# A change to a kernel

A Trainium2 kernel in raw Bass. Each change is traced through the code before it is run; then its result is given, and at the end why.

## The inputs

From the reference program:

~~~python
kernel_name = 'mk_decoder_postln_d1_seqx_r4_ecc4c3'
~~~

The reference program's inputs, by name, type and shape:

~~~text
x: float32 [32, 256, 256]
ctx_1024: float32 [32, 120, 256]
fside_1xSxS2_0: float32 [1, 256, 120]
L0_attn_Wq: float32 [256, 256]
L0_attn_Wk: float32 [16, 256]
L0_attn_Wv: float32 [16, 256]
L0_xattn_W1: float32 [256, 256]
L0_xattn_b1: float32 [256]
L0_xattn_W2: float32 [256, 256]
L0_xattn_b2: float32 [256]
L0_ffn_Wg: float32 [8, 256]
L0_ffn_W1: float32 [8, 1024, 256]
L0_ffn_b1: float32 [8, 1024]
L0_ffn_Wo: float32 [256, 512]
L0_ffn_bo: float32 [256]
~~~

## The kernel

This version passes the check below. Parts that the changes do not touch are left out, as marked.

~~~python
from contextlib import ExitStack
import numpy as np
import concourse.bass as bass
from concourse import mybir
F32 = mybir.dt.float32
BF16 = mybir.dt.bfloat16
F32R = mybir.dt.float32r
U32 = mybir.dt.uint32
ALU = mybir.AluOpType
ACT = mybir.ActivationFunctionType
AX = mybir.AxisListType
P = 128
EPS = 1e-5
# ... lines 14 to 17 left out
class Step:
    def __init__(self, j, r):
        self.j, self.r = j, r
    def back(self, k):
        return Step(self.j, self.r - k)
    @property
    def fixed(self):
        return isinstance(self.j, int)
    @property
    def n(self):
        return 4 * self.j + self.r
    @property
    def half(self):
        return 2 * self.j + self.r // 2
    @property
    def s2(self):
        return self.r % 2
    @property
    def s4(self):
        return self.r % 4
def attention(nc, ctx, io, dram):
    B, S, D = io["x"].shape
# ... lines 40 to 43 left out
    QC = S // P
    E = io["wg_t"].shape[1]
# ... lines 46 to 48 left out
    GROUP = 4 * SC
    NGROUP = B // 4
    STRIDE = dram["stride"]
    def sb(name, shape, dt=F32):
        return ctx.enter_context(nc.sbuf_tensor(name, shape, dt))
    def ps(name, shape, dt=F32):
        return ctx.enter_context(nc.psum_tensor(name, shape, dt))
    def sem(name):
        return ctx.enter_context(nc.semaphore(name))
    qstack = sb("qstack", [P, 4, NH, S], BF16)
    with (nc.sbuf_tensor("w1", [P, DC, D], F32) as w1, nc.sbuf_tensor("w2t", [P, DC, D], F32) as w2t,
          nc.sbuf_tensor("wc", [P, DC, D], F32) as wc, nc.sbuf_tensor("gram", [P, DC, D], F32) as gram,
          nc.sbuf_tensor("ctx_t", [P, DC, 2, GROUP], F32) as ctx_t):
# ... lines 62 to 69 left out
    ident = sb("ident", [P, P])
    ident_b = sb("ident_b", [P, P], BF16)
    neg_half = sb("neg_half", [P, QC])
    neg_one = sb("neg_one", [P, QC])
    eps_c = sb("eps_c", [P, QC])
# ... lines 75 to 111 left out
    csum = sb("csum", [P, 2, QC])
    crec = sb("crec", [P, 2, QC])
    cprob_t = sb("cprob_t", [SC, 2, S])
# ... lines 115 to 117 left out
    mv2 = sb("mv2", [P, 2, QC, 2])
    vare2 = sb("vare2", [P, 2, QC])
# ... lines 120 to 126 stand in the diff
    top = sb("top", [P, 2, QC, 8])
    topi = sb("topi", [P, 2, QC, 8], U32)
    topf = sb("topf", [P, 2, QC, 2])
    gneg = sb("gneg", [P, 2, QC])
    gexp = sb("gexp", [P, 2, QC, E])
# ... lines 132 to 136 left out
    before = sb("before", [P, P], BF16)
# ... lines 138 to 142 left out
    base = dram["base"]
# ... lines 144 to 163 left out
    sm = {n: sem(n) for n in names}
    def wait(eng, name, value):
        if isinstance(value, int) and value <= 0:
            return
        eng.wait_ge(sm[name], value)
    def done(b, per=1, k=None):
        k = per if k is None else k
        return per * b.n + k
    def active(b):
        return not b.fixed or 0 <= b.n < B
    def clamp(b):
        return Step(0, B - 1) if b.fixed and b.n >= B else b
    def pipeline(eng, step):
        for r in range(8):
            step(Step(0, r))
        with eng.Fori(2, B // 4) as j:
            for r in range(4):
                step(Step(j, r))
        for r in range(7):
            step(Step(B // 4, r))
# ... lines 184 to 191 left out
    block = ctx.enter_context(nc.Block())
    @block.sync
    def _(sp):
# ... lines 195 to 197 left out
        for k in range(KROWS // DK):
            sp.dma_start(wk[:, :, k * DK:(k + 1) * DK],
                         io["wk_t"].rearrange("(c p) o -> p c o", p=P)).then_inc(sm["projections_loaded"], 16)
# ... lines 201 to 210 left out
        def load_experts(t):
            H2 = dram["b1"].shape[1] // E
            if t.n == B + 1:
                sp.dma_start(dram["bo"][:, :], io["bo"].unsqueeze(0).to_broadcast([P, D])
                             ).then_inc(dram["biases_loaded"], 16)
                for e in range(E):
                    sp.dma_start(dram["b1"][:, e * H2:(e + 1) * H2], io["f1_b"][e].unsqueeze(0).to_broadcast([P, H2])
                                 ).then_inc(dram["biases_loaded"], 16)
            if t.n == B + 3:
                wait(sp, "pv_done", 4 * B)
                wait(sp, "exp_done", UNITS * B)
                for e in range(E):
                    sp.dma_start(dram["w1_raw"][:, :, e * H2:(e + 1) * H2],
                                 io["f1_t"][e].rearrange("(c p) h -> p c h", p=P)
                                 ).then_inc(dram["w1_loaded"][e], 16)
        def load_xt(b):
            if active(b):
                wait(sp, "kv_projected", done(b.back(2)))
                sp.dma_start(xt[:, b.s2], io["x_t"][bass.ds(b.n, 1)].rearrange("o (c p) s -> p (o c) s", p=P)
                             ).then_inc(sm[f"xt_loaded{b.s2}"], 16)
        def step(t):
# ... lines 232 to 242 stand in the diff
                wait(sp, "y1_ready", done(b.back(2)))
                sp.dma_start(xres[:, b.s2], io["x"][bass.ds(b.n, 1)].rearrange("o (c p) d -> p (o c) d", p=P)
                             ).then_inc(sm[f"xres_loaded{b.s2}"], 16)
            b = t.back(4)
            if active(b):
                wait(sp, "cross_out", done(b.back(2)))
                sp.dma_start(ctxv[:, b.s2], io["context"][bass.ds(b.n, 1)].rearrange("o k d -> (o k) d")
                             ).then_inc(sm[f"ctxv_loaded{b.s2}"], 16)
            b = t.back(2)
            if active(b):
                wait(sp, "m_copied", done(b))
                sp.dma_start(qstack[KROWS:KROWS + MROWS, b.s4], mrows[:, b.s2]).then_inc(sm[f"m_stacked{b.s2}"], 16)
            b = t
            if active(b):
                wait(sp, "q1_cast", done(b))
                wait(sp, "q_split", done(b, 2))
                sp.dma_start(dram["q"][b.s2].rearrange("t (c p) s -> p t c s", p=P), qpart[:, b.s2]
                             ).then_inc(sm["q_stored"], 16)
                wait(sp, "q_stored", done(b, 16))
                wait(sp, "scored", done(b.back(4), UNITS))
                for i, part in enumerate(QPART):
                    sp.dma_start(qstack[i * DK:(i + 1) * DK, b.s4],
                                 dram["q"][b.s2, part].rearrange("(h d) s -> d h s", d=DK)
                                 ).then_inc(sm[f"q_stacked{b.s2}"], 16)
            if t.fixed:
                load_experts(t)
        pipeline(sp, step)
        for s in range(2):
            sp.wait_ge(sm[f"x2_stored{s}"], 16 * (B // 2))
    @block.gpsimd
    def _(pool):
        pool.memset(ident[:, :], 0.0).then_inc(sm["pool_chain"], 1)
        pool.memset(neg_half[:, :], -0.5)
        pool.memset(neg_one[:, :], -1.0)
        pool.memset(eps_c[:, :], EPS)
        pool.memset(all_ones[:, :], 1.0)
        pool.memset(before[:, :], 1.0)
# ... lines 280 to 286 stand in the diff
        pool.iota(iota_e[:, :, :], pattern=[[0, QC], [1, E]], base=0, channel_multiplier=0,
                  allow_small_or_imprecise_dtypes=True)
# ... lines 289 to 291 left out
        pool.affine_select(out=ident[:, :], in_=ident[:, :], compare_op=ALU.not_equal, fill=1.0, base=0,
                           pattern=[[-1, P]], channel_multiplier=1).then_inc(sm["pool_chain"], 1)
        pool.wait_ge(sm["pool_chain"], 3)
        pool.affine_select(out=before[:, :], in_=before[:, :], compare_op=ALU.is_gt, fill=0.0, base=0,
                           pattern=[[1, P]], channel_multiplier=-1)
        pool.tensor_copy(ident_b[:, :], ident[:, :]).then_inc(sm["consts_made"], 1)
        def rstd(b, var, mv, vare, nmean, out, shift, ready):
            wait(pool, var, done(b))
            pool.tensor_tensor(vare[:, b.s2], mv[:, b.s2, :, 1], eps_c[:, :], ALU.add)
            pool.tensor_tensor(nmean[:, b.s2], mv[:, b.s2, :, 0], neg_one[:, :], ALU.mult).then_inc(sm[ready], 1)
            wait(pool, ready, 3 * b.n + 1)
            pool.tensor_tensor(out[:, b.s2], vare[:, b.s2], neg_half[:, :], ALU.pow).then_inc(sm[ready], 1)
            wait(pool, ready, 3 * b.n + 2)
            pool.tensor_tensor(shift[:, b.s2], nmean[:, b.s2], out[:, b.s2], ALU.mult).then_inc(sm[ready], 1)
        def step(t):
            b7, b6, b4 = t.back(7), t.back(6), t.back(4)
            if active(b6):
                rstd(b6, "var2_ready", mv2, vare2, nmean2, rstd2, shift2, "rstd2_ready")
            if active(t):
                wait(pool, "q_rest", done(t))
                wait(pool, "q_stored", done(t.back(2), 16))
                pool.tensor_tensor(qpart[:, t.s2, 1], qrest[:, t.s2], one_c[:, :].unsqueeze(2).to_broadcast([P, DC, S]),
                                   ALU.mult).then_inc(sm["q_split"], 1)
                wait(pool, "slots_ready", done(b7))
                wait(pool, "q_split", 2 * t.n + 1)
                pool.tensor_tensor(qpart[:, t.s2, 2], qrest[:, t.s2], qpart[:, t.s2, 1], ALU.subtract
                                   ).then_inc(sm["q_split"], 1)
            if active(b7):
                if not active(t):
                    wait(pool, "slots_ready", done(b7))
                for c in range(QC):
                    for k in range(2):
                        pool.indirect_dma_start(
                            out=dram["lists"], out_offset=bass.IndirectOffsetOnAxis(
                                ap=slots[:, b7.s2, 2 * c + k:2 * c + k + 1], axis=0),
                            in_=x2[:, b7.s2, c, :], in_offset=None).then_inc(sm[f"dispatched{b7.s2}"], 16)
            if active(b4):
                wait(pool, "att_normed", done(b4, 2))
                wait(pool, f"xres_loaded{b4.s2}", 16 * b4.half + 16)
                pool.tensor_tensor(y1[:, b4.s2], att[:, b4.s2], xres[:, b4.s2], ALU.add).then_inc(sm["y1_ready"], 1)
                rstd(b4, "var1_ready", mv1, vare1, nmean1, rstd1, shift1, "rstd1_ready")
# ... lines 333 to 336 left out
    def _(pe):
# ... lines 338 to 409 left out
        def step(t):
            b1, b2, b3, b4, b5, b6 = (t.back(k) for k in range(1, 7))
# ... lines 412 to 530 left out
    def _(act):
        copy = nc.scalar.copy
# ... lines 533 to 560 left out
        def step(t):
            b2, b3, b4, b5, b6 = (t.back(k) for k in range(2, 7))
            for u in range(UNITS):
# ... lines 564 to 592 left out
                if u == 7 and active(b5):
# ... lines 594 to 596 left out
                    for c in range(QC):
                        last = nc.scalar.activation(cprob[:, b5.s2, c, :], cscore[:, b5.s2, c, :], ACT.Exp,
                                                    bias=cnegmax[:, b5.s2, c:c + 1],
# ... lines 600 to 605 left out
                if u == 11 and active(b6):
                    wait(act, "gate_max", done(b6))
                    wait(act, "comb_ready", done(b6.back(2)))
                    for c in range(QC):
                        nc.scalar.activation(gexp[:, b6.s2, c, :], logits[:, b6.s2, c, :], ACT.Exp,
                                             bias=gneg[:, b6.s2, c:c + 1], accum_out=gsum[:, b6.s2, c:c + 1])
                        last = nc.scalar.activation(gtop[:, b6.s2, c, :], top[:, b6.s2, c, 0:2], ACT.Exp,
                                                    bias=gneg[:, b6.s2, c:c + 1])
# ... lines 614 to 638 left out
    def _(dve):
# ... lines 640 to 654 left out
        def stats(y, out, b, name):
# ... lines 656 to 689 left out
        def step(t):
            b1, b2, b4, b5, b6, b7 = (t.back(k) for k in (1, 2, 4, 5, 6, 7))
            gate = lambda k: dve.wait_ge(sm["gate_link"], done(b6, 7, k))
            for u in range(UNITS):
# ... lines 694 to 785 left out
                if u == 12 and active(b6):
                    wait(dve, "gate_exp", done(b6))
                    v.scalar_tensor_tensor(gden[:, b6.s2], gsum[:, b6.s2], GATE_EPS, gtop[:, b6.s2, :, 0], ALU.mult,
                                           ALU.add).then_inc(sm["gate_link"], 1)
# ... lines 790 to 799 left out
                if u == 13 and active(b5):
                    wait(dve, "cross_exp", done(b5))
                    v.reciprocal(crec[:, b5.s2], csum[:, b5.s2]).then_inc(sm["crec_ready"], 1)
# ... lines 803 to 805 left out
                if u == 14 and active(b5):
                    wait(dve, "crec_ready", done(b5))
                    wait(dve, "cross_out", done(b5))
                    for c in range(QC):
                        last = v.scalar_tensor_tensor(y2[:, b5.s2, c, :], psA[:, c * D:(c + 1) * D],
                                                      crec[:, b5.s2, c:c + 1], x1[:, b5.s2, c, :], ALU.mult, ALU.add)
                    last.then_inc(sm["y2_ready"], 1)
            if t.fixed and t.n == 0:
                copy_vectors()
            for g in context_group(t, UNITS):
                copy_keybias(g)
            if active(b6):
# ... lines 818 to 828 stand in the diff
                now, then = base[:, b6.s2, :], base[:, 1 - b6.s2, :]
                v.tensor_tensor(place[:, b6.s2], count[:, 0:QC, :], now.unsqueeze(1).to_broadcast([P, QC, E]), ALU.add)
                v.tensor_tensor(then, count[:, QC, :], now, ALU.add).then_inc(sm["slot_link"], 1)
# ... lines 832 to 852 stand in the diff
    wo_lo = sb("wo_lo", [P, HC, D], F32R)
    cnt = sb("cnt", [P, E])
# ... lines 855 to 859 left out
    number = sb("number", [P, TILES])
    past = sb("past", [P, TILES])
    rowf = sb("rowf", [P, TILES])
    expf = sb("expf", [P, TILES])
    row_tab = sb("row_tab", [P, TILES], I32)
# ... lines 865 to 897 stand in the diff
            return
# ... lines 899 to 914 stand in the diff
        eng.wait_ge(sm["w1_rounded"], e + 1)
# ... lines 916 to 972 stand in the diff
        pe.wait_ge(sm["consts_made2"], 2)
        pe.wait_ge(sm["tables_ready"], 2)
# ... lines 975 to 977 left out
        def product(out, hi, lo, w_hi, w_lo, chunks, columns, lo_ready):
            for k in range(chunks):
                part = slice(k * P, (k + 1) * P)
                mm(out, hi[:, part], w_hi[:, k, columns], start=k == 0, stop=False)
                mm(out, hi[:, part], w_lo[:, k, columns], start=False, stop=False)
            lo_ready()
            for k in range(chunks):
                last = mm(out, lo[:, k * P:(k + 1) * P], w_hi[:, k, columns], start=False, stop=k == chunks - 1)
            return last
        def load_expert(i):
            return pe.value_load(exp_tab[0:1, bass.ds(i.n, 1)], min_val=0, max_val=E - 1)
        ahead = []
        def step(t):
# ... lines 991 to 1028 stand in the diff
        act.wait_ge(sm["wo_loaded"], 16)
        copy(wo_hi[:, :, :], wo_raw[:, :, :]).then_inc(sm["wo_rounded"], 1)
        for e in range(E):
# ... lines 1032 to 1053 stand in the diff
        links = 0
        def link(ins):
            nonlocal links
# ... lines 1057 to 1059 left out
        dve.wait_ge(sm["consts_made2"], 2)
        last = base[:, 0, :]
        link(v.tensor_scalar(pad_place[:, :], last, partition[:, :], None, ALU.add))
        v.tensor_copy(pad_rows[:, :], pad_place[:, :]).then_inc(sm["pad_rows_ready"], 1)
# ... lines 1064 to 1068 left out
        for e in range(1, E):
            link(v.tensor_tensor(upto[:, e:e + 1], upto[:, e - 1:e], ntile[:, e:e + 1], ALU.add))
        link(v.tensor_scalar(skip[:, :], ntile[:, :], -float(P), float(STRIDE), ALU.mult, ALU.add))
        link(v.tensor_scalar(rowf[:, :], number[:, :], float(P), None, ALU.mult))
        link(v.memset(expf[:, :], 0.0))
        for e in range(E):
# ... lines 1075 to 1081 stand in the diff
        v.tensor_tensor(wo_lo[:, :, :], wo_raw[:, :, :], wo_hi[:, :, :].bitcast(F32), ALU.subtract
                        ).then_inc(sm["wo_split"], 1)
        for e in range(E):
            if e not in POOL_SPLITS:
                split_w1(v, dve, e, "w1_split")
        dve.wait_ge(sm["w1_split"], E - len(POOL_SPLITS))
# ... lines 1088 to 1224 stand in the diff
    H2 = io["f1_b"].shape[1]
    T = B * S
    stride = T + P
# ... lines 1228 to 1235 stand in the diff
            "biases_loaded": ctx.enter_context(nc.semaphore("biases_loaded")),
            "w1_loaded": [ctx.enter_context(nc.semaphore(f"w1_loaded{e}")) for e in range(E)],
            "stride": stride,
            "out": out,
# ... lines 1240 to 1246 stand in the diff
    from concourse import bacc
    from concourse.bass_utils import run_bass_kernel_spmd
    a = {k: np.asarray(v) for k, v in inputs.items()}
    D = a["x"].shape[2]
# ... lines 1251 to 1270 left out
    arrays, io = {}, {}
    for name, array in laid.items():
        array = np.ascontiguousarray(array)
        arrays[f"in_{name}"] = array
        io[name] = nc.dram_tensor(f"in_{name}", array.shape, mybir.dt.from_np(array.dtype), kind="ExternalInput").ap()
    out = nc.dram_tensor("out", a["x"].shape, F32, kind="ExternalOutput").ap()
    decoder_layer(nc, io, out)
    result = run_bass_kernel_spmd(nc, [arrays], core_ids=[0])
    return result.results[0]["out"]
~~~

## The check

Each version is built for the chip and then run in the instruction-level simulator with its race detector on. The run must end, and the outputs must be finite and agree with the reference within bounds. A version can fail by a data race, a semaphore race, a deadlock, NaN or inf, wrong values, a read of memory that it has not written, or a refusal by the build. The simulator fills memory that was never written with NaN and refuses most reads of bytes that still belong to an earlier tile.

## Change 1, to the kernel above

~~~diff
--- before.py
+++ after.py
@@ -120,7 +120,7 @@
     nmean2 = sb("nmean2", [P, 2, QC])
     rstd2 = sb("rstd2", [P, 2, QC])
     shift2 = sb("shift2", [P, 2, QC])
-    ROW = D + E + 1
+    ROW = D + E + 2
     x2 = sb("x2", [P, 2, QC, ROW])
     x2t = sb("x2t", [P, 2, DC, S])
     logits = sb("logits", [P, 2, QC, E])
@@ -232,11 +232,11 @@
             load_xt(t)
             if t.fixed and t.n == 0:
                 load_setup()
-            b = t.back(6)
+            b = t.back(7)
             if active(b):
-                wait(sp, "x2_ready", done(b))
-                rows = dram["sum"][0:B * S, :].rearrange("(b s) d -> b s d", s=S)[bass.ds(b.n, 1)]
-                sp.dma_start(rows.rearrange("o (c p) d -> p (o c) d", p=P), x2[:, b.s2, :, 0:D]
+                wait(sp, "comb_ready", done(b))
+                rows = dram["sum"].rearrange("(b s) d -> b s d", s=S)[bass.ds(b.n, 1)]
+                sp.dma_start(rows.rearrange("o (c p) d -> p (o c) d", p=P), x2[:, b.s2, :, 0:D + E]
                              ).then_inc(sm[f"x2_stored{b.s2}"], 16)
             b = t.back(3)
             if active(b):
@@ -280,7 +280,7 @@
         pool.iota(base[:, 0, :], pattern=[[STRIDE, E]], base=0, channel_multiplier=0,
                   allow_small_or_imprecise_dtypes=True)
         for s in range(2):
-            pool.iota(x2[:, s, :, D + E], pattern=[[P, QC]], base=s * S, channel_multiplier=1,
+            pool.iota(x2[:, s, :, D + E], pattern=[[2 * P, QC]], base=2 * s * S, channel_multiplier=2,
                       allow_small_or_imprecise_dtypes=True)
         pool.memset(one_c[:, :], 1.0)
         pool.memset(ones_row[:, :], 1.0)
@@ -818,11 +818,11 @@
                 gate(7)
                 wait(dve, "hot_ready", done(b6))
                 for c in range(QC):
-                    last = v.scalar_tensor_tensor(x2[:, b6.s2, c, D:D + E], gexp[:, b6.s2, c, :],
+                    v.scalar_tensor_tensor(x2[:, b6.s2, c, D:D + E], gexp[:, b6.s2, c, :],
                                                   gden[:, b6.s2, c:c + 1], hotsum[:, b6.s2, c, :], ALU.mult, ALU.mult)
-                last.then_inc(sm["comb_ready"], 1)
+                v.tensor_copy(x2[:, b6.s2, :, D + E + 1], topf[:, b6.s2, :, 0]).then_inc(sm["comb_ready"], 1)
                 if not b6.fixed or b6.n >= 2:
-                    v.tensor_scalar(x2[:, b6.s2, :, D + E], x2[:, b6.s2, :, D + E], float(2 * S), None, ALU.add)
+                    v.tensor_scalar(x2[:, b6.s2, :, D + E], x2[:, b6.s2, :, D + E], float(4 * S), None, ALU.add)
                 wait(dve, "counted", done(b6))
                 wait(dve, "slot_link", 3 * b6.n - 2)
                 count = psB[:, 0:3 * E].rearrange("p (c e) -> p c e", e=E)
@@ -832,21 +832,29 @@
         pipeline(dve, step)
 def experts(nc, ctx, io, dram):
     base = dram["base"]
-    T, D = dram["sum"].shape
-    T -= P
+    T = dram["sum"].shape[0]
+    D = io["x"].shape[2]
     E, _, H2 = io["f1_t"].shape
     H = H2 // 2
     DC, HC = D // P, H // P
-    ROW = D + E + 1
+    ROW = dram["lists"].shape[1]
+    ID, FIRST = D + E, D + E + 1
     STRIDE = dram["stride"]
     TILES = 2 * T // P + E
+    QC = 2
+    PAIRS = T // (QC * P)
     def sb(name, shape, dt=F32):
         return ctx.enter_context(nc.sbuf_tensor(name, shape, dt))
     def ps(name, shape, dt=F32):
         return ctx.enter_context(nc.psum_tensor(name, shape, dt))
     I32 = mybir.dt.int32
+    with (nc.sbuf_tensor("rows", [P, 4, QC, 2 * H], F32) as rows, nc.sbuf_tensor("row_sum", [P, 4, H], F32) as row_sum,
+          nc.sbuf_tensor("x2in", [P, 4, QC, D + E], F32) as x2in, nc.sbuf_tensor("y", [P, 4, QC, D], F32) as y):
+        pass
     w1_lo = sb("w1_lo", [P, DC, E * H2], F32R)
     ident = sb("ident2", [P, P])
+    with nc.sbuf_tensor("result", [P, 4, QC, D], F32) as result:
+        pass
     w1_hi = sb("w1_hi", [P, DC, E * H2], F32R)
     w1_raw, b1, bo = dram["w1_raw"], dram["b1"], dram["bo"]
     wo_hi = sb("wo_hi", [P, HC, D], F32R)
@@ -865,33 +873,45 @@
     exp_tab = sb("exp_tab", [P, TILES], I32)
     pad_place = sb("pad_place", [P, E])
     pad_rows = sb("pad_rows", [P, E], U32)
-    pad = sb("pad", [P, ROW])
     partition = sb("partition", [P, 1])
-    with nc.sbuf_tensor("wo_raw", [P, HC, D], F32) as wo_raw:
+    with nc.sbuf_tensor("wo_raw", [P, HC, D], F32) as wo_raw, nc.sbuf_tensor("pad", [P, 2 * E, ROW], F32) as pad:
         pass
     xe = sb("xe", [P, 4, ROW])
     hb = sb("hb", [P, 2, H])
-    g = sb("g", [P, 2, H])
+    g = sb("g", [P, 4, H])
     sig = sb("sig", [P, 2, H])
-    yb = sb("yb", [P, 2, D])
-    y = sb("y", [P, 2, D])
     xet_hi = sb("xet_hi", [P, 2, DC * P], F32R)
     xet_lo = sb("xet_lo", [P, 2, DC * P], F32R)
     gt_hi = sb("gt_hi", [P, 2, HC * P], F32R)
     gt_lo = sb("gt_lo", [P, 2, HC * P], F32R)
-    weight = sb("weight", [P, 4, 1])
-    token = sb("token", [P, 4], U32)
-    psX = ps("psX", [P, 512])
-    psG = ps("psG", [P, 512])
+    away = sb("away", [P, 4])
+    slot = sb("slot", [P, 4], U32)
+    csum = sb("csum2", [P, 2, QC])
+    stats = sb("stats3", [P, 4, QC, 6])
+    mv = sb("mv3", [P, 4, QC, 2])
+    vare = sb("vare3", [P, 4, QC])
+    rstd = sb("rstd3", [P, 4, QC])
+    nmean = sb("nmean3", [P, 4, QC])
+    shift = sb("shift3", [P, 4, QC])
+    neg_one = sb("neg_one3", [P, QC])
+    eps_c = sb("eps3", [P, QC])
+    neg_half = sb("neg_half3", [P, QC])
+    psX = ps("psX", [P, 2, 512])
     psHa = ps("psHa", [P, 2, 512])
     psHb = ps("psHb", [P, 2, 512])
-    psY = ps("psY", [P, 2, 512])
+    psG = psHa
+    psY = psHb
     names = ["wo_loaded", "w1_split_pool", "consts_made2", "pads_written", "table_link", "tables_ready", "pad_rows_ready",
              "xe_loaded0", "xe_loaded1", "xe_loaded2", "xe_loaded3",
-             "x_transposed", "b_product", "a_product", "g_transposed", "y_product",
+             "x_transposed", "b_product", "a_product",
              "w1_rounded", "w1_split", "wo_rounded", "wo_split",
-             "xet_rounded", "xet_split", "sig_ready", "gt_rounded", "gt_split",
-             "hb_ready", "ha_ready", "g_ready", "yb_ready", "y_ready", "token_ready", "summed"]
+             "xet_rounded", "xet_split", "sig_ready", "away_ready",
+             "hb_ready", "ha_ready", "g_ready", "g_stored0", "g_stored1", "g_stored2", "g_stored3",
+             "rows_loaded0", "rows_loaded1", "rows_loaded2", "rows_loaded3",
+             "x2_loaded0", "x2_loaded1", "x2_loaded2", "x2_loaded3",
+             "rows_added", "g_transposed", "gt_rounded", "gt_split", "y_product", "csum_ready", "x2_biased", "y_ready",
+             "stats3_ready", "var3_ready", "rstd3_ready", "normed",
+             "result_stored0", "result_stored1", "result_stored2", "result_stored3"]
     sm = {n: ctx.enter_context(nc.semaphore(n)) for n in names}
     def wait(eng, name, value):
         if isinstance(value, int) and value <= 0:
@@ -899,16 +919,26 @@
         eng.wait_ge(sm[name], value)
     def done(i, per=1):
         return per * (i.n + 1)
-    def active(i):
-        return not i.fixed or 0 <= i.n < TILES
+    def ring(i):
+        return 16 * (i.j + i.r // 4)
+    def active(i, count=TILES):
+        return not i.fixed or 0 <= i.n < count
     def pipeline(eng, step):
         for r in range(8):
             step(Step(0, r))
         with eng.Fori(2, TILES // 4) as j:
             for r in range(4):
                 step(Step(j, r))
+        for r in range(3):
+            step(Step(TILES // 4, r))
+    def pair_pipeline(eng, step):
+        for r in range(8):
+            step(Step(0, r))
+        with eng.Fori(2, PAIRS // 4) as j:
+            for r in range(4):
+                step(Step(j, r))
         for r in range(4):
-            step(Step(TILES // 4, r))
+            step(Step(PAIRS // 4, r))
     POOL_SPLITS = (1, 4, 6)
     def split_w1(ops, eng, e, name):
         part = slice(e * H2, (e + 1) * H2)
@@ -916,57 +946,99 @@
         ops.tensor_tensor(w1_lo[:, :, part], w1_raw[:, :, part], w1_hi[:, :, part].bitcast(F32), ALU.subtract
                           ).then_inc(sm[name], 1)
     block = ctx.enter_context(nc.Block())
+    stored_rows = dram["g_rows"][0:2 * T, :].rearrange("(b p c k) h -> b p c (k h)", p=P, c=QC, k=2)
+    x2_rows = dram["sum"].rearrange("(b p c) d -> b p c d", p=P, c=QC)
+    out = dram["out"].rearrange("b s d -> (b s) d").rearrange("(b p c) d -> b p c d", p=P, c=QC)
     @block.sync
     def _(sp):
         sp.dma_start(wo_raw[:, :, :], io["wo_t"].rearrange("(c p) d -> p c d", p=P)).then_inc(sm["wo_loaded"], 16)
         sp.wait_ge(sm["wo_split"], 1)
         sp.wait_ge(sm["tables_ready"], 2)
-        sp.wait_ge(sm["pads_written"], 16 * (E + 2))
+        sp.wait_ge(sm["pads_written"], 16 * (E + 1))
         def step(t):
             if active(t):
-                wait(sp, "y_ready", done(t.back(4)))
-                row = sp.value_load(row_tab[0:1, bass.ds(t.n, 1)], min_val=0, max_val=E * STRIDE)
+                wait(sp, "g_ready", done(t.back(4)))
+                row = sp.value_load(row_tab[0:1, bass.ds(t.n, 1)], min_val=0, max_val=E * STRIDE + (E - 1) * P)
                 sp.dma_start(xe[:, t.s4], dram["lists"][bass.ds(row, P), :]).then_inc(sm[f"xe_loaded{t.s4}"], 16)
         pipeline(sp, step)
+        sp.wait_ge(sm["a_product"], TILES)
+        def load_x2(t):
+            wait(sp, "y_ready", done(t.back(4), QC))
+            sp.dma_start(x2in[:, t.s4], x2_rows[bass.ds(t.n, 1)].rearrange("o p c d -> (o p) c d")
+                         ).then_inc(sm[f"x2_loaded{t.s4}"], 16)
+        def load_rows(t):
+            wait(sp, "rows_added", done(t.back(4), QC))
+            sp.dma_start(rows[:, t.s4], stored_rows[bass.ds(t.n, 1)].rearrange("o p c h -> (o p) c h")
+                         ).then_inc(sm[f"rows_loaded{t.s4}"], 16)
+        for n in range(4):
+            load_x2(Step(0, n))
+        for s in range(4):
+            sp.wait_ge(sm[f"g_stored{s}"], 16 * (TILES // 4))
+        def pair_step(t):
+            if active(t, PAIRS):
+                load_rows(t)
+                if not t.fixed or t.n >= 4:
+                    load_x2(t)
+        pair_pipeline(sp, pair_step)
     @block.gpsimd
     def _(pool):
         pool.memset(ident[:, :], 0.0)
-        pool.memset(pad[:, :], 0.0).then_inc(sm["consts_made2"], 1)
+        pool.memset(pad[:, :, :], 0.0).then_inc(sm["consts_made2"], 1)
         pool.iota(partition[:, :], pattern=[[0, 1]], base=0, channel_multiplier=1, allow_small_or_imprecise_dtypes=True)
         pool.iota(listbase[:, :], pattern=[[STRIDE, E]], base=0, channel_multiplier=0,
                   allow_small_or_imprecise_dtypes=True)
         pool.iota(number[:, :], pattern=[[1, TILES]], base=0, channel_multiplier=0, allow_small_or_imprecise_dtypes=True)
+        pool.memset(eps_c[:, :], EPS)
+        pool.memset(neg_one[:, :], -1.0)
+        pool.memset(neg_half[:, :], -0.5)
         pool.wait_ge(sm["consts_made2"], 1)
         pool.affine_select(out=ident[:, :], in_=ident[:, :], compare_op=ALU.not_equal, fill=1.0, base=0,
                            pattern=[[-1, P]], channel_multiplier=1)
-        pool.iota(pad[:, ROW - 1:ROW], pattern=[[0, 1]], base=T, channel_multiplier=1,
+        pool.iota(pad[:, :, ID], pattern=[[2 * P, 2 * E]], base=2 * T, channel_multiplier=2,
                   allow_small_or_imprecise_dtypes=True).then_inc(sm["consts_made2"], 1)
         pool.wait_ge(sm["consts_made2"], 2)
-        pool.dma_start(dram["lists"][E * STRIDE:E * STRIDE + P, :], pad[:, :]).then_inc(sm["pads_written"], 16)
-        pool.dma_start(dram["sum"][T:T + P, :], pad[:, 0:D]).then_inc(sm["pads_written"], 16)
+        pool.dma_start(dram["lists"][E * STRIDE:E * STRIDE + E * P, :].rearrange("(k p) r -> p k r", p=P), pad[:, E:, :]
+                       ).then_inc(sm["pads_written"], 16)
         pool.wait_ge(sm["pad_rows_ready"], 1)
         for e in range(E):
             pool.indirect_dma_start(out=dram["lists"], out_offset=bass.IndirectOffsetOnAxis(
-                ap=pad_rows[:, e:e + 1], axis=0), in_=pad[:, :], in_offset=None).then_inc(sm["pads_written"], 16)
+                ap=pad_rows[:, e:e + 1], axis=0), in_=pad[:, e, :], in_offset=None).then_inc(sm["pads_written"], 16)
         for e in POOL_SPLITS:
             split_w1(pool, pool, e, "w1_split_pool")
         def step(t):
-            i, o = t.back(2), t.back(3)
-            if active(i):
-                wait(pool, "y_ready", done(o))
-                wait(pool, "summed", 16 * o.n)
-                wait(pool, "yb_ready", done(i))
-                pool.tensor_tensor(y[:, i.s2], yb[:, i.s2], weight[:, i.s4].to_broadcast([P, D]), ALU.mult
-                                   ).then_inc(sm["y_ready"], 1)
+            o = t.back(2)
+            if active(t):
+                wait(pool, f"xe_loaded{t.s4}", ring(t) + 16)
+                wait(pool, "g_ready", done(o))
+                pool.tensor_tensor(away[:, t.s4:t.s4 + 1], xe[:, t.s4, FIRST:FIRST + 1],
+                                   expf[:, bass.ds(t.n, 1)], ALU.subtract).then_inc(sm["away_ready"], 1)
             if active(o):
-                if o.fixed and not active(i):
-                    wait(pool, "y_ready", done(o))
-                    wait(pool, "summed", 16 * o.n)
-                pool.indirect_dma_start(out=dram["sum"], out_offset=bass.IndirectOffsetOnAxis(
-                    ap=token[:, o.s4:o.s4 + 1], axis=0), in_=y[:, o.s2], in_offset=None, compute_op=ALU.add
-                    ).then_inc(sm["summed"], 16)
+                if not active(t):
+                    wait(pool, "g_ready", done(o))
+                pool.indirect_dma_start(out=dram["g_rows"], out_offset=bass.IndirectOffsetOnAxis(
+                    ap=slot[:, o.s4:o.s4 + 1], axis=0), in_=g[:, o.s4], in_offset=None
+                    ).then_inc(sm[f"g_stored{o.s4}"], 16)
         pipeline(pool, step)
-        pool.wait_ge(sm["summed"], 16 * TILES)
+        def pair_step(t):
+            if active(t, PAIRS):
+                wait(pool, f"rows_loaded{t.s4}", ring(t) + 16)
+                for c in range(QC):
+                    wait(pool, "g_transposed", QC * t.n + c - 3)
+                    pool.tensor_tensor(row_sum[:, t.s2 * QC + c], rows[:, t.s4, c, 0:H], rows[:, t.s4, c, H:2 * H], ALU.add
+                                       ).then_inc(sm["rows_added"], 1)
+            b = t.back(3)
+            if active(b, PAIRS):
+                wait(pool, "var3_ready", done(b))
+                wait(pool, "normed", done(b.back(4)))
+                pool.tensor_tensor(vare[:, b.s4], mv[:, b.s4, :, 1], eps_c[:, :], ALU.add)
+                pool.tensor_tensor(nmean[:, b.s4], mv[:, b.s4, :, 0], neg_one[:, :], ALU.mult
+                                   ).then_inc(sm["rstd3_ready"], 1)
+                wait(pool, "rstd3_ready", 3 * b.n + 1)
+                pool.tensor_tensor(rstd[:, b.s4], vare[:, b.s4], neg_half[:, :], ALU.pow).then_inc(sm["rstd3_ready"], 1)
+                wait(pool, "rstd3_ready", 3 * b.n + 2)
+                pool.tensor_tensor(shift[:, b.s4], nmean[:, b.s4], rstd[:, b.s4], ALU.mult
+                                   ).then_inc(sm["rstd3_ready"], 1)
+        pair_pipeline(pool, pair_step)
     @block.tensor
     def _(pe):
         mm = nc.tensor.matmul
@@ -991,38 +1063,44 @@
             i = t.back(1)
             if active(i):
                 e = ahead.pop() if ahead else load_expert(i)
-            i = t
-            if active(i):
-                wait(pe, f"xe_loaded{i.s4}", 16 * (i.j + i.r // 4) + 16)
-                wait(pe, "xet_split", done(i.back(1)))
+            if active(t):
+                wait(pe, f"xe_loaded{t.s4}", ring(t) + 16)
+                wait(pe, "xet_split", done(t.back(2)))
                 for k in range(DC):
-                    last = nc.tensor.transpose(psX[:, k * P:(k + 1) * P], xe[:, i.s4, k * P:(k + 1) * P], ident[:, :])
+                    last = nc.tensor.transpose(psX[:, t.s2, k * P:(k + 1) * P], xe[:, t.s4, k * P:(k + 1) * P],
+                                               ident[:, :])
                 last.then_inc(sm["x_transposed"], 1)
-            i = t.back(1)
             if active(i):
                 wait(pe, "xet_rounded", done(i))
                 wait(pe, "hb_ready", done(i.back(2)))
                 product(psHb[:, i.s2, :], xet_hi[:, i.s2], xet_lo[:, i.s2], w1_hi, w1_lo, DC, bass.ds(e * H2 + H, H),
                         lambda: wait(pe, "xet_split", done(i))).then_inc(sm["b_product"], 1)
-            o = t.back(2)
-            if active(o):
-                wait(pe, "g_ready", done(o))
-                wait(pe, "gt_split", done(o.back(1)))
-                for k in range(HC):
-                    last = nc.tensor.transpose(psG[:, k * P:(k + 1) * P], g[:, o.s2, k * P:(k + 1) * P], ident[:, :])
-                last.then_inc(sm["g_transposed"], 1)
-            if active(i):
                 wait(pe, "ha_ready", done(i.back(2)))
                 product(psHa[:, i.s2, :], xet_hi[:, i.s2], xet_lo[:, i.s2], w1_hi, w1_lo, DC, bass.ds(e * H2, H),
                         lambda: None).then_inc(sm["a_product"], 1)
             if active(i) and active(t) and t.r % 4 != 3:
                 ahead.append(load_expert(t))
-            if active(o):
-                wait(pe, "gt_rounded", done(o))
-                wait(pe, "yb_ready", done(o.back(2)))
-                product(psY[:, o.s2, 0:D], gt_hi[:, o.s2], gt_lo[:, o.s2], wo_hi, wo_lo, HC, slice(0, D),
-                        lambda: wait(pe, "gt_split", done(o))).then_inc(sm["y_product"], 1)
         pipeline(pe, step)
+        def combine(m, s, c):
+            wait(pe, "gt_rounded", m + 1)
+            wait(pe, "y_ready", m - 1)
+            product(psY[:, c, 0:D], gt_hi[:, c], gt_lo[:, c], wo_hi, wo_lo, HC, slice(0, D),
+                    lambda: wait(pe, "gt_split", m + 1)).then_inc(sm["y_product"], 1)
+        def pair_step(t):
+            b = t.back(1)
+            for c in range(QC):
+                if active(t, PAIRS):
+                    wait(pe, "rows_added", QC * t.n + c + 1)
+                    wait(pe, "gt_split", QC * t.n + c - 1)
+                    for k in range(HC):
+                        last = nc.tensor.transpose(psG[:, c, k * P:(k + 1) * P],
+                                                   row_sum[:, t.s2 * QC + c, k * P:(k + 1) * P], ident[:, :])
+                    last.then_inc(sm["g_transposed"], 1)
+                if c == 0 and active(b, PAIRS):
+                    combine(QC * t.n - 1, b, 1)
+                if c == 1 and active(t, PAIRS):
+                    combine(QC * t.n, t, 0)
+        pair_pipeline(pe, pair_step)
     @block.scalar
     def _(act):
         copy = nc.scalar.copy
@@ -1032,22 +1110,36 @@
             act.wait_ge(dram["w1_loaded"][e], 16)
             copy(w1_hi[:, :, e * H2:(e + 1) * H2], w1_raw[:, :, e * H2:(e + 1) * H2]).then_inc(sm["w1_rounded"], 1)
         def step(t):
-            i = t
-            if active(i):
-                wait(act, "x_transposed", done(i))
-                wait(act, "a_product", done(i.back(2)))
-                copy(xet_hi[:, i.s2], psX[:, 0:D]).then_inc(sm["xet_rounded"], 1)
-            o = t.back(2)
-            if active(o):
-                wait(act, "g_transposed", done(o))
-                wait(act, "y_product", done(o.back(2)))
-                copy(gt_hi[:, o.s2], psG[:, :]).then_inc(sm["gt_rounded"], 1)
+            if active(t):
+                wait(act, "x_transposed", done(t))
+                wait(act, "a_product", done(t.back(2)))
+                copy(xet_hi[:, t.s2], psX[:, t.s2, 0:D]).then_inc(sm["xet_rounded"], 1)
             i = t.back(1)
             if active(i):
                 wait(act, "hb_ready", done(i))
                 wait(act, "g_ready", done(i.back(2)))
                 nc.scalar.activation(sig[:, i.s2], hb[:, i.s2], ACT.Sigmoid).then_inc(sm["sig_ready"], 1)
         pipeline(act, step)
+        def pair_step(t):
+            for c in range(QC):
+                if active(t, PAIRS):
+                    wait(act, "g_transposed", QC * t.n + c + 1)
+                    wait(act, "y_product", QC * t.n + c - 1)
+                    copy(gt_hi[:, c], psG[:, c]).then_inc(sm["gt_rounded"], 1)
+            b = t.back(3)
+            if active(b, PAIRS):
+                wait(act, "rstd3_ready", 3 * b.n + 3)
+                wait(act, f"result_stored{b.s4}", ring(b))
+                for c in range(QC):
+                    last = nc.scalar.activation(result[:, b.s4, c, :], y[:, b.s4, c, :], ACT.Identity,
+                                                scale=rstd[:, b.s4, c:c + 1], bias=shift[:, b.s4, c:c + 1])
+                last.then_inc(sm["normed"], 1)
+                wait(act, "normed", done(b))
+                act.dma_start(out[bass.ds(b.n, 1)].rearrange("o p c d -> (o p) c d"), result[:, b.s4]
+                              ).then_inc(sm[f"result_stored{b.s4}"], 16)
+        pair_pipeline(act, pair_step)
+        for s in range(4):
+            act.wait_ge(sm[f"result_stored{s}"], 16 * (PAIRS // 4))
     @block.vector
     def _(dve):
         v = nc.vector
@@ -1075,7 +1167,7 @@
             link(v.tensor_scalar(past[:, :], number[:, :], upto[:, e:e + 1], None, ALU.is_ge))
             link(v.scalar_tensor_tensor(rowf[:, :], past[:, :], skip[:, e:e + 1], rowf[:, :], ALU.mult, ALU.add))
             link(v.tensor_tensor(expf[:, :], expf[:, :], past[:, :], ALU.add))
-        v.tensor_scalar(row_tab[:, :], rowf[:, :], float(E * STRIDE), None, ALU.min).then_inc(sm["tables_ready"], 1)
+        v.tensor_scalar(row_tab[:, :], rowf[:, :], float(E * STRIDE + (E - 1) * P), None, ALU.min).then_inc(sm["tables_ready"], 1)
         v.tensor_scalar(exp_tab[:, :], expf[:, :], float(E - 1), None, ALU.min).then_inc(sm["tables_ready"], 1)
         dve.wait_ge(sm["tables_ready"], 2)
         dve.wait_ge(sm["wo_rounded"], 1)
@@ -1088,137 +1180,68 @@
         dve.wait_ge(sm["wo_split"], 1)
         dve.wait_ge(dram["biases_loaded"], 16 * (1 + E))
         def step(t):
-            x, i, o = t, t.back(1), t.back(2)
+            x, i = t, t.back(1)
             if active(x):
                 wait(dve, "xet_rounded", done(x))
-                v.tensor_tensor(xet_lo[:, x.s2], psX[:, 0:D], xet_hi[:, x.s2].bitcast(F32), ALU.subtract
+                v.tensor_tensor(xet_lo[:, x.s2], psX[:, x.s2, 0:D], xet_hi[:, x.s2].bitcast(F32), ALU.subtract
                                 ).then_inc(sm["xet_split"], 1)
             if active(i):
                 e = dve.value_load(exp_tab[0:1, bass.ds(i.n, 1)], min_val=0, max_val=E - 1)
-                wait(dve, f"xe_loaded{i.s4}", 16 * (i.j + i.r // 4) + 16)
-                wait(dve, "summed", 16 * (i.n - 3))
                 wait(dve, "b_product", done(i))
                 wait(dve, "sig_ready", done(i.back(2)))
                 v.tensor_tensor(hb[:, i.s2], psHb[:, i.s2, :], b1[:, bass.ds(e * H2 + H, H)], ALU.add
                                 ).then_inc(sm["hb_ready"], 1)
-                v.tensor_copy(token[:, i.s4:i.s4 + 1], xe[:, i.s4, ROW - 1:ROW])
-                v.tensor_copy(weight[:, i.s4], xe[:, i.s4, bass.ds(e + D, 1)]).then_inc(sm["token_ready"], 1)
-            if active(o):
-                wait(dve, "gt_rounded", done(o))
-                v.tensor_tensor(gt_lo[:, o.s2], psG[:, :], gt_hi[:, o.s2].bitcast(F32), ALU.subtract
-                                ).then_inc(sm["gt_split"], 1)
-            if active(i):
+                wait(dve, "away_ready", done(i))
+                wait(dve, f"g_stored{i.s4}", ring(i))
+                v.scalar_tensor_tensor(slot[:, i.s4:i.s4 + 1], away[:, i.s4:i.s4 + 1], 0.0, xe[:, i.s4, ID:ID + 1],
+                                       ALU.not_equal, ALU.add)
                 wait(dve, "a_product", done(i))
-                wait(dve, "g_transposed", done(i.back(2)))
-                v.tensor_tensor(g[:, i.s2], psHa[:, i.s2, :], b1[:, bass.ds(e * H2, H)], ALU.add
+                v.tensor_tensor(g[:, i.s4], psHa[:, i.s2, :], b1[:, bass.ds(e * H2, H)], ALU.add
                                 ).then_inc(sm["ha_ready"], 1)
                 wait(dve, "ha_ready", done(i))
                 wait(dve, "sig_ready", done(i))
-                v.tensor_tensor(g[:, i.s2], g[:, i.s2], sig[:, i.s2], ALU.mult).then_inc(sm["g_ready"], 1)
-            if active(o):
-                wait(dve, "y_product", done(o))
-                wait(dve, "y_ready", done(o.back(2)))
-                v.tensor_tensor(yb[:, o.s2], psY[:, o.s2, 0:D], bo[:, :], ALU.add).then_inc(sm["yb_ready"], 1)
+                v.scalar_tensor_tensor(g[:, i.s4], g[:, i.s4], xe[:, i.s4, bass.ds(e + D, 1)], sig[:, i.s2], ALU.mult,
+                                       ALU.mult).then_inc(sm["g_ready"], 1)
         pipeline(dve, step)
-def final_norm(nc, ctx, io, dram):
-    T, D = dram["sum"].shape
-    T -= P
-    QC = 4
-    B = T // (P * QC)
-    def sb(name, shape, dt=F32):
-        return ctx.enter_context(nc.sbuf_tensor(name, shape, dt))
-    total = sb("total", [P, 4, QC, D])
-    stats = sb("stats3", [P, 4, QC, 6])
-    mv = sb("mv3", [P, 4, QC, 2])
-    vare = sb("vare3", [P, 4, QC])
-    rstd = sb("rstd3", [P, 4, QC])
-    nmean = sb("nmean3", [P, 4, QC])
-    shift = sb("shift3", [P, 4, QC])
-    neg_one = sb("neg_one3", [P, QC])
-    eps_c = sb("eps3", [P, QC])
-    neg_half = sb("neg_half3", [P, QC])
-    result = sb("result", [P, 4, QC, D])
-    names = ["consts_made3", "stats3_ready", "var3_ready", "rstd3_ready", "normed"]
-    names += [f"total_loaded{s}" for s in range(4)] + [f"result_stored{s}" for s in range(4)]
-    sm = {n: ctx.enter_context(nc.semaphore(n)) for n in names}
-    def wait(eng, name, value):
-        if isinstance(value, int) and value <= 0:
-            return
-        eng.wait_ge(sm[name], value)
-    def active(b):
-        return not b.fixed or 0 <= b.n < B
-    def pipeline(eng, step):
-        for r in range(8):
-            step(Step(0, r))
-        with eng.Fori(2, B // 4) as j:
-            for r in range(4):
-                step(Step(j, r))
-        for r in range(3):
-            step(Step(B // 4, r))
-    block = ctx.enter_context(nc.Block())
-    rows = dram["sum"][0:T, :].rearrange("(b p c) d -> b p c d", p=P, c=QC)
-    out = dram["out"].rearrange("b s d -> (b s) d").rearrange("(b p c) d -> b p c d", p=P, c=QC)
-    @block.sync
-    def _(sp):
-        def step(t):
-            if active(t):
-                wait(sp, "normed", t.n - 3)
-                sp.dma_start(total[:, t.s4], rows[bass.ds(t.n, 1)].rearrange("o p c d -> (o p) c d")
-                             ).then_inc(sm[f"total_loaded{t.s4}"], 16)
-        pipeline(sp, step)
-    @block.scalar
-    def _(act):
-        def step(t):
-            b = t.back(3)
-            if active(b):
-                wait(act, "rstd3_ready", 3 * b.n + 3)
-                wait(act, f"result_stored{b.s4}", 16 * (b.j + b.r // 4))
+        def split_rows(t, c):
+            wait(dve, "gt_rounded", QC * t.n + c + 1)
+            v.tensor_tensor(gt_lo[:, c], psG[:, c], gt_hi[:, c].bitcast(F32), ALU.subtract
+                            ).then_inc(sm["gt_split"], 1)
+        def finish(b, c):
+            wait(dve, "y_product", QC * b.n + c + 1)
+            if c == 0:
+                wait(dve, "normed", done(b.back(4)))
+                wait(dve, "x2_biased", done(b))
+            v.tensor_tensor(y[:, b.s4, c, :], psY[:, c, 0:D], x2in[:, b.s4, c, 0:D], ALU.add).then_inc(sm["y_ready"], 1)
+        def pair_step(t):
+            b, q = t.back(1), t.back(2)
+            if active(t, PAIRS):
+                wait(dve, f"x2_loaded{t.s4}", ring(t) + 16)
+                v.tensor_reduce(csum[:, t.s2], x2in[:, t.s4, :, D:D + E], AX.X, ALU.add).then_inc(sm["csum_ready"], 1)
+                split_rows(t, 0)
+            if active(b, PAIRS):
+                finish(b, 1)
+            if active(q, PAIRS):
+                wait(dve, "stats3_ready", done(q))
+            if active(t, PAIRS):
+                wait(dve, "csum_ready", done(t))
                 for c in range(QC):
-                    last = nc.scalar.activation(result[:, b.s4, c, :], total[:, b.s4, c, :], ACT.Identity,
-                                                scale=rstd[:, b.s4, c:c + 1], bias=shift[:, b.s4, c:c + 1])
-                last.then_inc(sm["normed"], 1)
-                wait(act, "normed", b.n + 1)
-                act.dma_start(out[bass.ds(b.n, 1)].rearrange("o p c d -> (o p) c d"), result[:, b.s4]
-                              ).then_inc(sm[f"result_stored{b.s4}"], 16)
-        pipeline(act, step)
-        for s in range(4):
-            act.wait_ge(sm[f"result_stored{s}"], 16 * (B // 4))
-    @block.gpsimd
-    def _(pool):
-        pool.memset(eps_c[:, :], EPS)
-        pool.memset(neg_one[:, :], -1.0)
-        pool.memset(neg_half[:, :], -0.5).then_inc(sm["consts_made3"], 1)
-        pool.wait_ge(sm["consts_made3"], 1)
-        def step(t):
-            b = t.back(2)
-            if active(b):
-                wait(pool, "var3_ready", b.n + 1)
-                pool.tensor_tensor(vare[:, b.s4], mv[:, b.s4, :, 1], eps_c[:, :], ALU.add)
-                pool.tensor_tensor(nmean[:, b.s4], mv[:, b.s4, :, 0], neg_one[:, :], ALU.mult
-                                   ).then_inc(sm["rstd3_ready"], 1)
-                wait(pool, "rstd3_ready", 3 * b.n + 1)
-                pool.tensor_tensor(rstd[:, b.s4], vare[:, b.s4], neg_half[:, :], ALU.pow).then_inc(sm["rstd3_ready"], 1)
-                wait(pool, "rstd3_ready", 3 * b.n + 2)
-                pool.tensor_tensor(shift[:, b.s4], nmean[:, b.s4], rstd[:, b.s4], ALU.mult
-                                   ).then_inc(sm["rstd3_ready"], 1)
-        pipeline(pool, step)
-    @block.vector
-    def _(dve):
-        v = nc.vector
-        def step(t):
-            b = t.back(1)
-            if active(b):
-                wait(dve, "stats3_ready", b.n + 1)
-            if active(t):
-                wait(dve, f"total_loaded{t.s4}", 16 * (t.j + t.r // 4) + 16)
+                    last = v.scalar_tensor_tensor(x2in[:, t.s4, c, 0:D], bo[:, :], csum[:, t.s2, c:c + 1],
+                                                  x2in[:, t.s4, c, 0:D], ALU.mult, ALU.add)
+                last.then_inc(sm["x2_biased"], 1)
+            if active(q, PAIRS):
                 for c in range(QC):
-                    last = v.bn_stats(stats[:, t.s4, c, :], total[:, t.s4, c, :])
+                    last = v.bn_aggr(mv[:, q.s4, c, :], stats[:, q.s4, c, :])
+                last.then_inc(sm["var3_ready"], 1)
+            if active(b, PAIRS):
+                wait(dve, "y_ready", QC * b.n + QC)
+                for c in range(QC):
+                    last = v.bn_stats(stats[:, b.s4, c, :], y[:, b.s4, c, :])
                 last.then_inc(sm["stats3_ready"], 1)
-            if active(b):
-                for c in range(QC):
-                    last = v.bn_aggr(mv[:, b.s4, c, :], stats[:, b.s4, c, :])
-                last.then_inc(sm["var3_ready"], 1)
-        pipeline(dve, step)
+            if active(t, PAIRS):
+                split_rows(t, 1)
+                finish(t, 0)
+        pair_pipeline(dve, pair_step)
 def decoder_layer(nc, io, out):
     B, S, D = io["x"].shape
     E = io["wg_t"].shape[1]
@@ -1228,8 +1251,9 @@
     with ExitStack() as ctx:
         dram = {
             "q": nc.dram_tensor("q_parts", (2, 3, D, S), BF16, kind="Internal").ap(),
-            "sum": nc.dram_tensor("sums", (T + P, D), F32, kind="Internal").ap(),
-            "lists": nc.dram_tensor("lists", (E * stride + P, D + E + 1), F32, kind="Internal").ap(),
+            "sum": nc.dram_tensor("sums", (T, D + E), F32, kind="Internal").ap(),
+            "g_rows": nc.dram_tensor("g_rows", (2 * (T + 2 * E * P), H2 // 2), F32, kind="Internal").ap(),
+            "lists": nc.dram_tensor("lists", (E * (stride + P), D + E + 2), F32, kind="Internal").ap(),
             "base": ctx.enter_context(nc.sbuf_tensor("base", [P, 2, E], F32)),
             "b1": ctx.enter_context(nc.sbuf_tensor("f_b1", [P, E * H2], F32)),
             "bo": ctx.enter_context(nc.sbuf_tensor("f_bo", [P, D], F32)),
@@ -1240,7 +1264,7 @@
         }
         with nc.sbuf_tensor("w1_raw", [P, D // P, E * H2], F32) as w1_raw:
             dram["w1_raw"] = w1_raw
-        for phase in (attention, experts, final_norm):
+        for phase in (attention, experts):
             with ExitStack() as own:
                 phase(nc, own, io, dram)
 def kernel(**inputs):
~~~

### Trace

1. Hunks in order.
 - Attention: `ROW` becomes D+E+2. The sync store of x2 moves from `t.back(6)`/`x2_ready` to `t.back(7)`/`comb_ready` and widens to 0:D+E. The id iota is doubled. DVE adds a `tensor_copy` of topf into column D+E+1, which carries `comb_ready`; the id step becomes 4*S.
 - Experts buffers: `rows`, `row_sum`, `x2in`, `y` placed under `w1_lo`; `result` under `w1_hi`; `pad` [P,2E,ROW] beside `wo_raw`. g has 4 slots, psX 2 banks, psG=psHa, psY=psHb. There are new semaphores, `ring` and `pair_pipeline`.
 - Sync: pads_written 16*(E+1), xe loads, then x2in and rows loads. Pool: pads, `away`, scatter to `g_rows`, row sums, rstd. PE: the tile loop loses wo, a pair loop gains it. ACT: same, plus normalise and store. DVE: slot, weighted g, csum, finish, stats.
 - `final_norm` goes; the DRAM shapes `sum`, `lists` change and `g_rows` is added.

2. Is x2 still stored for every batch? Sync runs t up to B+6 (`range(7)` in the epilogue), so b = t-7 reaches B-1. The end wait 16*(B//2) matches.

3. Can the later store deadlock? Sync step t waits `comb_ready` of t-7, which DVE gives at the end of its step t-1. Batch b is normalised at about step b+6 (y2 is made at u 14 of step b+5) and would need the store of b-2, issued in sync step b+5, which needs DVE step b+4. No cycle. The x2 writer's lines are left out; it had to wait for the old store of 0:D. The comb write of b follows that writer through logits and the gate, so columns D:D+E are guarded too. The id update writes column D+E, outside the stored range.

4. Column FIRST: the copy follows the gate chain on DVE and precedes the slot instructions, so the pool dispatch behind `slots_ready` sees it. topf[...,0] is taken as the top expert's index; its writer is left out. Ids: 2*(s*S+c*P+p), plus 4*S each second batch, equals 2*token.

5. Sizes: `gt_hi[:, c]` against a 512-wide psG gives H=512. Two w1 copies on chip point to D=256, and E=8 fits POOL_SPLITS. w1_lo is 2*8*1024*4 = 65536 B. rows 32768 + row_sum 8192 + x2in 8448 + y 8192 = 57600, inside w1_lo. result 8192 is inside w1_hi and starts after ident. ident is not overlapped.
 The later buffers lose yb, y and pad and gain 4096 in g, so the total shrinks slightly. PSUM is 6 banks.

6. pad lies at 4096..21120 from the start of xe, so it overlaps the end of xe (4256), hb (to 8352), g (to 16544), sig (to 20640) and part of xet_hi. Can one be written before the pad DMAs end? The first xe load waits `pads_written` 16*(E+1), and one plain plus E indirect DMAs give exactly that. xet_hi follows x_transposed, which follows xe_loaded; hb, sig and g come later. Closed by that wait. wo_raw is covered by `wo_split`.

7. Pad ids: 2T+2P*k+2p, k<16; with the added 0 or 1 they stay below 2T+4EP, the height of `g_rows`. Tail tile i reads row E*STRIDE+i*P. The total of ceil(n/P) is at least 2T/P, so i ≤ E-1 and the clamp never repeats a row. `lists` has E*STRIDE+E*P rows, so the last P-row read ends on the edge. Indices are unique in and across scatters.

8. slot = id + (FIRST != expf[t]). A token's top expert gets row 2*token, the other 2*token+1; all 2T rows are written before they are read. expf is complete before `tables_ready`, which sync waits before xe, and pool waits xe_loaded. The pad weight is 0, so g is a finite 0.

9. Tile loop, t=0: away(0) needs xe. PE transposes into psX[0], ACT rounds, DVE splits. t=1: b_product(0), hb, sig; DVE waits away_ready 1, writes slot, then g. t=2: pool waits g_ready 1 and scatters tile 0.
 Reuse at i=4: `g_stored0` ≥ 16. In the loop with i=Step(j,-1), ring is 16*(j-1), the count of earlier slot-3 stores. away(t) waits g_ready(t-2), which covers the DVE read of t-4. xe reload waits g_ready(t-4), which follows DVE, pool and PE reads. psX reuse waits `xet_split` t-2 and xet_hi waits `a_product` t-2. Pool at t=TILES+1 scatters the last tile.
 The removed DVE wait on xe_loaded is replaced by away_ready. One semaphore per slot keeps completions apart; the Trainium skill warns that a shared one can pass early.

10. Do the aliased loads overtake the last matmul? `sp.wait_ge(sm["a_product"], TILES)` precedes load_x2. The last a_product is the last w1_lo and w1_hi read, as matmuls complete in program order. row_sum follows rows_loaded, y follows y_product, and result follows rstd3; all come after it. Rows loads wait every g_stored at 16*(TILES//4); TILES=4B+8 divides by 4.

11. psG on psHa: the last tile reader is DVE's g; g_ready leads to the store, the rows load, rows_added and the transpose. psY on psHb is likewise ordered.

12. Pair step 0: PE transposes m=0 and m=1, ACT rounds with no wait on products, DVE splits 0, biases x2in, splits 1. combine(0) needs gt_split 1, then finish(0,0). Step 1: transpose m=2 needs gt_split 1; combine(1) needs gt_split 2, already given; DVE split m=2 then finish(0,1) at y_product 2; transpose m=3 needs gt_split 2; ACT m=3 needs y_product 2; combine(2) needs y_ready 1. No cycle.
 General reuse: psY at m needs y_ready m-1, psG at m needs gt_split m-1, row_sum needs g_transposed m-3, gt_hi needs y_product m-1. All are exact.

13. mv WAR: DVE writes mv of q in step q+2, after finish(q+1,0) waited normed of q-3, which covers pool's read of q-4. y waits normed b-4. x2in reload waits y_ready 2(n-3), both halves of t-4. result waits ring(b). The epilogue of 4 steps takes b=t-3 to PAIRS-1.
 Progress: ACT step t needs pool step t, which needs var3(t-3) from DVE step t-1. DVE step t needs normed(t-4) from ACT step t-1. It descends.

14. Values: the sum over k of w*h times wo, plus bo times the sum of weights, plus x2, equals the old sum. Token order (b p c) matches in `x2_rows`, `stored_rows` and `out`.

15. Operands: the scalar `xe[:, i.s4, bass.ds(e + D, 1)]` is [P,1] fp32 at a register offset, a slice previously read as a tensor. The Trainium skill allows [P,1] pointer scalars and says nothing against this one. Pool touches no PSUM. About 62 visible semaphores stay below the 256 on the core, of which some are reserved. eps_c, neg_one and neg_half precede the iota carrying consts_made2 2, which pool awaits.

16. No fault was found. The riskiest access is the x2in/rows load over w1_lo, closed by the wait on `a_product` at TILES. The remaining doubt is the left-out x2 writer and the builder's view of the register-offset scalar. The forecast is a pass.

Verdict before the run: it passes the check (chance of passing: 82 in 100).

### Result

The version passed the check. It also gave the right result on a Trainium2 chip.

## Why change 1 passed

A near version failed with a data race:

~~~text
RaceCondition: Single-core race (core 0)
WRITE(g_rows) without proper synchronization with prior op WRITE(g_rows) that updates g_stored3 to 528, but this WRITE only waited on g_stored3 >= 512. Both are SDMA packets (numbered per (queue, engine) ring, over the whole run, in the order their producers registered them): prior is packet #268 on SWDGE queue 0 (qPoolDynamic) engine 6; current is packet #269 on SWDGE queue 0 (qPoolDynamic) engine 0: different SDMA engines of one queue, and nothing but a waited semaphore orders packets across engines. Remedy: wait the earlier DMA's semaphore before issuing the later one, or keep every packet  [cut]
[cut]
~~~

From that version to this one:

~~~diff
--- before.py
+++ after.py
@@ -874,7 +874,6 @@
     pad_place = sb("pad_place", [P, E])
     pad_rows = sb("pad_rows", [P, E], U32)
-    pad = sb("pad", [P, ROW])
     partition = sb("partition", [P, 1])
-    with nc.sbuf_tensor("wo_raw", [P, HC, D], F32) as wo_raw:
+    with nc.sbuf_tensor("wo_raw", [P, HC, D], F32) as wo_raw, nc.sbuf_tensor("pad", [P, 2 * E, ROW], F32) as pad:
         pass
     xe = sb("xe", [P, 4, ROW])
@@ -960,5 +959,5 @@
             if active(t):
                 wait(sp, "g_ready", done(t.back(4)))
-                row = sp.value_load(row_tab[0:1, bass.ds(t.n, 1)], min_val=0, max_val=E * STRIDE)
+                row = sp.value_load(row_tab[0:1, bass.ds(t.n, 1)], min_val=0, max_val=E * STRIDE + (E - 1) * P)
                 sp.dma_start(xe[:, t.s4], dram["lists"][bass.ds(row, P), :]).then_inc(sm[f"xe_loaded{t.s4}"], 16)
         pipeline(sp, step)
@@ -985,5 +984,5 @@
     def _(pool):
         pool.memset(ident[:, :], 0.0)
-        pool.memset(pad[:, :], 0.0).then_inc(sm["consts_made2"], 1)
+        pool.memset(pad[:, :, :], 0.0).then_inc(sm["consts_made2"], 1)
         pool.iota(partition[:, :], pattern=[[0, 1]], base=0, channel_multiplier=1, allow_small_or_imprecise_dtypes=True)
         pool.iota(listbase[:, :], pattern=[[STRIDE, E]], base=0, channel_multiplier=0,
@@ -996,12 +995,13 @@
         pool.affine_select(out=ident[:, :], in_=ident[:, :], compare_op=ALU.not_equal, fill=1.0, base=0,
                            pattern=[[-1, P]], channel_multiplier=1)
-        pool.iota(pad[:, ID:ID + 1], pattern=[[0, 1]], base=2 * T, channel_multiplier=2,
+        pool.iota(pad[:, :, ID], pattern=[[2 * P, 2 * E]], base=2 * T, channel_multiplier=2,
                   allow_small_or_imprecise_dtypes=True).then_inc(sm["consts_made2"], 1)
         pool.wait_ge(sm["consts_made2"], 2)
-        pool.dma_start(dram["lists"][E * STRIDE:E * STRIDE + P, :], pad[:, :]).then_inc(sm["pads_written"], 16)
+        pool.dma_start(dram["lists"][E * STRIDE:E * STRIDE + E * P, :].rearrange("(k p) r -> p k r", p=P), pad[:, E:, :]
+                       ).then_inc(sm["pads_written"], 16)
         pool.wait_ge(sm["pad_rows_ready"], 1)
         for e in range(E):
             pool.indirect_dma_start(out=dram["lists"], out_offset=bass.IndirectOffsetOnAxis(
-                ap=pad_rows[:, e:e + 1], axis=0), in_=pad[:, :], in_offset=None).then_inc(sm["pads_written"], 16)
+                ap=pad_rows[:, e:e + 1], axis=0), in_=pad[:, e, :], in_offset=None).then_inc(sm["pads_written"], 16)
         for e in POOL_SPLITS:
             split_w1(pool, pool, e, "w1_split_pool")
@@ -1168,5 +1168,5 @@
             link(v.scalar_tensor_tensor(rowf[:, :], past[:, :], skip[:, e:e + 1], rowf[:, :], ALU.mult, ALU.add))
             link(v.tensor_tensor(expf[:, :], expf[:, :], past[:, :], ALU.add))
-        v.tensor_scalar(row_tab[:, :], rowf[:, :], float(E * STRIDE), None, ALU.min).then_inc(sm["tables_ready"], 1)
+        v.tensor_scalar(row_tab[:, :], rowf[:, :], float(E * STRIDE + (E - 1) * P), None, ALU.min).then_inc(sm["tables_ready"], 1)
         v.tensor_scalar(exp_tab[:, :], expf[:, :], float(E - 1), None, ALU.min).then_inc(sm["tables_ready"], 1)
         dve.wait_ge(sm["tables_ready"], 2)
@@ -1253,6 +1253,6 @@
             "q": nc.dram_tensor("q_parts", (2, 3, D, S), BF16, kind="Internal").ap(),
             "sum": nc.dram_tensor("sums", (T, D + E), F32, kind="Internal").ap(),
-            "g_rows": nc.dram_tensor("g_rows", (2 * (T + P), H2 // 2), F32, kind="Internal").ap(),
-            "lists": nc.dram_tensor("lists", (E * stride + P, D + E + 2), F32, kind="Internal").ap(),
+            "g_rows": nc.dram_tensor("g_rows", (2 * (T + 2 * E * P), H2 // 2), F32, kind="Internal").ap(),
+            "lists": nc.dram_tensor("lists", (E * (stride + P), D + E + 2), F32, kind="Internal").ap(),
             "base": ctx.enter_context(nc.sbuf_tensor("base", [P, 2, E], F32)),
             "b1": ctx.enter_context(nc.sbuf_tensor("f_b1", [P, E * H2], F32)),
~~~

The easiest place to break was the padding. `g_rows` is filled by plain scatters, and those of neighbouring tiles are in flight together. Pool waits no earlier tile's `g_stored` before scattering; only the reuse of a g slot is guarded, by `wait(dve, f"g_stored{i.s4}", ring(i))`. That is safe only while no two tiles in flight together name the same row.

In the near version every pad carried ids `base=2 * T, channel_multiplier=2`, one set of P ids for all experts. `row_tab` was clamped at `E * STRIDE`, so surplus tiles re-read one pad block. Two tiles then scattered to the same `g_rows` rows. The message reports this: a WRITE of `g_rows` that raises `g_stored3` to 528, and another that had waited only for 512, on different SDMA engines. The message does not name the tiles, but 528 is 16 * 33, the 33rd store of slot 3, which is tile 131. The later write had waited only for 512, so it is one of the three tiles after it. Real tokens have distinct ids, so only pad rows can coincide.

Here `pattern=[[2 * P, 2 * E]]` gives 2E blocks of distinct ids: `pad[:, e, :]` ends expert e's list, and `pad[:, E:, :]` fills E tail blocks. The raised clamp `E * STRIDE + (E - 1) * P` gives each surplus tile its own block. The rule, that only a waited semaphore orders packets across engines, comes from the message and the Trainium skill's DMA page. The disjoint rows come from the code.

The trace in hindsight. The forecast was right. Step 7 decided it: at most E surplus tiles, a clamp that "never repeats a row", and indices "unique in and across scatters". Recounted with E=8 and P=128, the largest index is 2T+2*128*15+2*127+1 = 2T+4095, below 2T+4096. Step 7 left unsaid that each expert's list end is read by at most one tile, the one holding its last rows. Steps 3 and 4 leaned on left-out writers of x2 and topf, and step 5 inferred D=256. The result settles those doubts, and the register-offset scalar of step 15, for this build, the simulator run and the reported chip run.

To carry over. When padded tiles scatter to DRAM with several scatters in flight and no wait between them, check that padding rows carry destination indices distinct across experts and surplus tiles, and that a clamp does not make two tiles read the same block.
